# Pipeline fill reworked: token-bias add of the first two sequences on VectorE, first-sequence scores and masks in the ordinary stage, earlier v1 evacuation

A Trainium2 kernel in raw Bass, reviewed for correctness before it was run.

## The reference

~~~python
import numpy as np
import jax
import jax.numpy as jnp
def _softmax(x, axis=-1):
    return jax.nn.softmax(x, axis=axis)
def _gelu(x):
    return jax.nn.gelu(x, approximate=True)
def _silu(x):
    return jax.nn.silu(x)
def _sigmoid(x):
    return jax.nn.sigmoid(x)
def _layernorm(x, axis=-1, eps=1e-05):
    m = jnp.mean(x, axis=axis, keepdims=True)
    v = jnp.var(x, axis=axis, keepdims=True)
    return (x - m) / jnp.sqrt(v + eps)
def _scatter_add(tgt, idx, src, axis=0):
    return tgt.at[idx].add(src)
def _segment_sum(src, seg, n):
    return jax.ops.segment_sum(src, seg, n)
kernel_name = 'mk_lm_tower_d1_tok_ids1024_r4_6319af'
def setup_inputs(seed: int=0):
    np.random.seed(seed)
    _w = jnp.asarray
    def _rec_inputs():
        import jax
        import jax.numpy as jnp
        _rk = jax.random.key(seed)
        x = jax.random.randint(jax.random.fold_in(_rk, 1), (16, 512), 0, 12564, jnp.int32)
        return x
    x = _rec_inputs()
    def _L0_tok_setup():
        import jax, jax.numpy as jnp
        import numpy as np
        VOCAB = 50257
        NUM_DIM = 256
        BATCH = 4
        SEQ = 1024
        key = jax.random.key(seed)
        k_tok, k_w, k_b = jax.random.split(key, 3)
        tokens = jax.random.randint(k_tok, (BATCH, SEQ), 0, VOCAB)
        weight = jax.random.normal(k_w, (NUM_DIM, VOCAB), dtype=jnp.float32) * 0.02
        bias = jax.random.normal(k_b, (NUM_DIM,), dtype=jnp.float32) * 0.02
        return {'tokens': tokens, 'weight': weight, 'bias': bias}
    _L0_tok_all = _L0_tok_setup()
    _L0_tok_in = {k: v for k, v in _L0_tok_all.items() if k in ('weight', 'bias')}
    del _L0_tok_all
    def _L0_attn_setup():
        import jax, jax.numpy as jnp
        import numpy as np
        H = 16
        EPS = 1e-12
        def _l2norm(t):
            n = jnp.sqrt(jnp.sum(t * t, axis=-1, keepdims=True))
            return t / jnp.maximum(n, EPS)
        key = jax.random.key(seed)
        ks = jax.random.split(key, 7)
        B, L, D = (2, 512, 256)
        s = 0.02
        return {'x': jax.random.normal(ks[0], (B, L, D), dtype=jnp.float32), 'Wq': jax.random.normal(ks[1], (D, D), dtype=jnp.float32) * s, 'Wk': jax.random.normal(ks[2], (D, D), dtype=jnp.float32) * s, 'Wv': jax.random.normal(ks[3], (D, D), dtype=jnp.float32) * s, 'Wo': jax.random.normal(ks[4], (D, D), dtype=jnp.float32) * s, 'Wb': jax.random.normal(ks[5], (D, H), dtype=jnp.float32) * s, 'bb': jnp.zeros((H,), dtype=jnp.float32)}
    _L0_attn_all = _L0_attn_setup()
    _L0_attn_in = {k: v for k, v in _L0_attn_all.items() if k in ('Wq', 'Wk', 'Wv', 'Wo', 'Wb', 'bb')}
    del _L0_attn_all
    def _L0_ffn_setup():
        import jax, jax.numpy as jnp
        import numpy as np
        B, S, D = (8, 1024, 256)
        E, R, K = (6, 16, 2)
        key = jax.random.key(seed)
        ks = jax.random.split(key, 9)
        sc = 0.02
        return {'x': jax.random.normal(ks[0], (B, S, D), jnp.float32), 'base_W': jax.random.normal(ks[1], (D, D), jnp.float32) * sc, 'base_b': jax.random.normal(ks[2], (D,), jnp.float32) * sc, 'shared_A': jax.random.normal(ks[3], (R, D), jnp.float32) * sc, 'shared_B': jax.random.normal(ks[4], (D, R), jnp.float32) * sc, 'routed_A': jax.random.normal(ks[5], (E, R, D), jnp.float32) * sc, 'routed_B': jax.random.normal(ks[6], (E, D, R), jnp.float32) * sc, 'router_W': jax.random.normal(ks[7], (E, D), jnp.float32) * sc, 'router_b': jax.random.normal(ks[8], (E,), jnp.float32) * sc}
    _L0_ffn_all = _L0_ffn_setup()
    _L0_ffn_in = {k: v for k, v in _L0_ffn_all.items() if k in ('base_W', 'base_b', 'shared_A', 'shared_B', 'routed_A', 'routed_B', 'router_W', 'router_b')}
    del _L0_ffn_all
    return {'x': x, 'L0_tok_weight': _L0_tok_in['weight'], 'L0_tok_bias': _L0_tok_in['bias'], 'L0_attn_Wq': _L0_attn_in['Wq'], 'L0_attn_Wk': _L0_attn_in['Wk'], 'L0_attn_Wv': _L0_attn_in['Wv'], 'L0_attn_Wo': _L0_attn_in['Wo'], 'L0_attn_Wb': _L0_attn_in['Wb'], 'L0_attn_bb': _L0_attn_in['bb'], 'L0_ffn_base_W': _L0_ffn_in['base_W'], 'L0_ffn_base_b': _L0_ffn_in['base_b'], 'L0_ffn_shared_A': _L0_ffn_in['shared_A'], 'L0_ffn_shared_B': _L0_ffn_in['shared_B'], 'L0_ffn_routed_A': _L0_ffn_in['routed_A'], 'L0_ffn_routed_B': _L0_ffn_in['routed_B'], 'L0_ffn_router_W': _L0_ffn_in['router_W'], 'L0_ffn_router_b': _L0_ffn_in['router_b']}
def reference(x, L0_tok_weight, L0_tok_bias, L0_attn_Wq, L0_attn_Wk, L0_attn_Wv, L0_attn_Wo, L0_attn_Wb, L0_attn_bb, L0_ffn_base_W, L0_ffn_base_b, L0_ffn_shared_A, L0_ffn_shared_B, L0_ffn_routed_A, L0_ffn_routed_B, L0_ffn_router_W, L0_ffn_router_b):
    import jax
    import jax.numpy as jnp
    def _L0_tok_ref(tokens, weight, bias):
        import jax, jax.numpy as jnp
        import numpy as np
        VOCAB = 50257
        NUM_DIM = 256
        BATCH = 4
        SEQ = 1024
        table = weight.T
        return jnp.take(table, tokens, axis=0) + bias
    def _L0_attn_ref(x, Wq, Wk, Wv, Wo, Wb, bb):
        import jax, jax.numpy as jnp
        import numpy as np
        H = 16
        EPS = 1e-12
        def _l2norm(t):
            n = jnp.sqrt(jnp.sum(t * t, axis=-1, keepdims=True))
            return t / jnp.maximum(n, EPS)
        B, L, Dm = x.shape
        Dh = Dm // H
        q = (x @ Wq).reshape(B, L, H, Dh)
        k = (x @ Wk).reshape(B, L, H, Dh)
        v = (x @ Wv).reshape(B, L, H, Dh)
        beta = jax.nn.sigmoid(x @ Wb + bb)
        q = _l2norm(q)
        k = _l2norm(k)
        scores = jnp.einsum('blhd,bthd->bhlt', q, k)
        scores = scores * beta.transpose(0, 2, 1)[:, :, None, :]
        mask = jnp.tril(jnp.ones((L, L), dtype=scores.dtype))
        scores = scores * mask
        out = jnp.einsum('bhlt,bthe->blhe', scores, v).reshape(B, L, Dm)
        return out @ Wo
    def _L0_ffn_ref(x, base_W, base_b, shared_A, shared_B, routed_A, routed_B, router_W, router_b):
        import jax, jax.numpy as jnp
        import numpy as np
        B, S, D = (8, 1024, 256)
        E, R, K = (6, 16, 2)
        base_out = jax.lax.stop_gradient(jnp.einsum('bsi,oi->bso', x, base_W) + base_b)
        shared_out = jnp.einsum('bsr,or->bso', jnp.einsum('bsi,ri->bsr', x, shared_A), shared_B)
        logits = jnp.einsum('bsi,ei->bse', x, router_W) + router_b
        gate = jax.nn.softmax(logits, axis=-1)
        topk_w, topk_i = jax.lax.top_k(gate, K)
        sparse_w = jnp.sum(jax.nn.one_hot(topk_i, E, dtype=gate.dtype) * topk_w[..., None], axis=-2)
        sparse_w = sparse_w / (jnp.sum(sparse_w, axis=-1, keepdims=True) + 1e-06)
        h = jnp.einsum('bsi,eri->bser', x, routed_A)
        routed_outs = jnp.einsum('bser,eor->bseo', h, routed_B)
        routed_out = jnp.einsum('bseo,bse->bso', routed_outs, sparse_w)
        return base_out + shared_out + routed_out
    h = _L0_tok_ref(x, L0_tok_weight, L0_tok_bias)
    h = h + _L0_attn_ref(_layernorm(h, axis=-1), L0_attn_Wq, L0_attn_Wk, L0_attn_Wv, L0_attn_Wo, L0_attn_Wb, L0_attn_bb)
    h = h + _L0_ffn_ref(_layernorm(h, axis=-1), L0_ffn_base_W, L0_ffn_base_b, L0_ffn_shared_A, L0_ffn_shared_B, L0_ffn_routed_A, L0_ffn_routed_B, L0_ffn_router_W, L0_ffn_router_b)
    return h
_drawn_inputs = setup_inputs
def setup_inputs(seed=0):
    import zlib
    import numpy as np
    out = dict(_drawn_inputs(seed))
    spreads = {'L0_attn_bb': (0.0, 0.1)}
    factors = {'L0_ffn_base_b': 5.886,
     'L0_ffn_shared_A': 4.305,
     'L0_ffn_shared_B': 3.906,
     'L0_ffn_routed_A': 6.566,
     'L0_ffn_routed_B': 6.297,
     'L0_ffn_router_W': 8.0,
     'L0_ffn_router_b': 8.0}
    for name, (base, spread) in spreads.items():
        noise = np.random.default_rng([zlib.crc32(name.encode()), seed]).standard_normal(out[name].shape)
        drawn = base * np.exp(spread * noise) if base else spread * noise
        out[name] = jnp.asarray(drawn.astype(out[name].dtype))
    for name, factor in factors.items():
        out[name] = (out[name] * factor).astype(out[name].dtype)
    return out
~~~

## The kernel before

This version passed the check below.

Parts that the change does not touch are left out, as marked.

~~~python
import numpy as np
import concourse.bass as bass
from concourse import mybir
F32 = mybir.dt.float32
BF16 = mybir.dt.bfloat16
F32R = mybir.dt.float32r
U32 = mybir.dt.uint32
ALU = mybir.AluOpType
ACT = mybir.ActivationFunctionType
AX = mybir.AxisListType
P = 128
SEQS = 16
L = 512
T = L // P
D = 256
KH = D // P
H = 16
DH = D // H
HM = H // KH
PAIRS = H // 2
UNITS = 4
UH = H // UNITS
E = 6
R = 16
AR = E * R + R
NR = AR + E
BR = AR + 1
VZ = 48
EPS_LN = 1e-5
EPS_NORM2 = 1e-12 ** 2
LN_SCALE = 65536.0
ROOT_SCALE = 256.0
RANK_EPS = 1e-6
FRONT = ["q0", "q1", "k0", "k1", "v0", "v1", "n0", "v2", "v3", "n1", "t0", "t1", "t2", "t3"]
FRONT_ACT = [u for u in FRONT if u[0] != "n"]
NF, NFA = len(FRONT), len(FRONT_ACT)
GATE_STEPS = 12
KNORM_STEPS = 3
Q_ORDER = {"high": 0, "middle": 1, "low": 2}
K_ORDER = {"high": 2, "middle": 1, "low": 0}
Q_BLOCKS = [(0, 3, 0), (3, 2, 0), (5, 1, 0)]
K_BLOCKS = [(0, 3, 0), (3, 2, 1), (5, 1, 2)]
BLOCKS = 6
PARTS = 3
STACK_INCS = 16 * (len(Q_BLOCKS) + len(K_BLOCKS))
SR = DH * BLOCKS
class Seq:
    def __init__(self, j, offset):
        self.number = j * 2 + offset
        self.parity = offset % 2
        self.half = j + offset // 2
    def at(self, per_sequence, k):
        return self.number * per_sequence + k
    def at_half(self, per_sequence, k):
        return self.half * per_sequence + k
def is_first(seq):
    return isinstance(seq.number, int) and seq.number == 0
def wait_for(engine, semaphore, value):
    if isinstance(value, int) and value <= 0:
        return
    engine.wait_ge(semaphore, value)
def stand(engine, semaphore):
    engine.sem_inc(semaphore, 1)
def v_heads(buffer, t, pair, n):
    x = buffer[:, t, pair:pair + n, :].rearrange("p g (three d) -> p g three d", d=DH)
    return x[:, :, 0:3:2, :]
def steps(engine, run):
    def step(j, s, loop=False):
        stages = ((s + 2, Seq(j, s + 2)), (s + 1, Seq(j, s + 1)), (s, Seq(j, s)), (s - 1, Seq(j, s - 1)))
        run(*[seq if loop or 0 <= number < SEQS else None for number, seq in stages])
    for s in range(-2, 2):
        step(0, s)
    with engine.Fori(0, (SEQS - 4) // 2) as j:
        step(j, 2, True)
        step(j, 3, True)
    for s in range(SEQS - 2, SEQS + 1):
        step(0, s)
def build(nc, tokens, table, tok_bias, w_q, w_k, w_vb, bb, w_o, w_base, w_ar, w_b, router_b,
          ident_in, causal_in, headmask_in, order_in, scratch, out):
    from contextlib import ExitStack
    with ExitStack() as ctx:
        def sb(name, shape, dt=F32):
            return ctx.enter_context(nc.sbuf_tensor(name, shape, dt))
        def ps(name, shape):
            return ctx.enter_context(nc.psum_tensor(name, shape, F32))
        def sem(name):
            return ctx.enter_context(nc.semaphore(name))
        idx_all = sb("idx_all", [P, SEQS * T], U32)
        bias_tok = sb("bias_tok", [P, D])
        wq = [sb(f"wq_{part}", [P, KH, D], F32R) for part in ("high", "low")]
        wk = [sb(f"wk_{part}", [P, KH, D], F32R) for part in ("high", "low")]
        wvb = sb("wvb", [P, KH, D + H])
        bbeta = sb("bbeta", [P, H])
# ... lines 94 to 104 left out
        idx = sb("idx", [P, T], U32)
        rows = sb("rows", [P, T, D])
        h = [sb(f"h{i}", [P, T, D]) for i in range(2)]
        st1 = sb("st1", [P, T, 6])
# ... lines 109 to 259 left out
        LOADED = 16 * len(loads)
        with nc.Block() as block:
            @block.sync
            def _(sp):
                sp.dma_start(idx_all[:], tokens).then_inc(idx_loaded, 16)
                sp.dma_start(bias_tok[:], tok_bias.partition_broadcast(P)).then_inc(bias_loaded, 16)
                sp.dma_start(ident[:], ident_in).then_inc(ident_loaded, 16)
                for i, w in enumerate((w_q, w_k)):
# ... lines 268 to 270 left out
                def stack(a, x, part, low_ready, written, stacked, blocks):
# ... lines 272 to 276 left out
                    stand(sp, sp_stood)
                    wait_for(sp, scored, a.at(T * UNITS, -T * UNITS))
                    for block_, n, i in blocks:
                        sp.dma_start(stacked[DH * block_:DH * (block_ + n)].rearrange("p h k l -> p (h k l)"),
                                     parts[i:i + n].rearrange("i (d h) n -> (i d) (h n)", d=DH)) \
                          .then_inc(stack_landed[a.parity], 16)
                def run(n, a, b, c):
# ... lines 284 to 286 left out
                    if c:
                        if b:
                            sp.wait_ge(out_ready, c.at(T, T))
                            sp.dma_start(out_t[c.number], h2[c.parity][:]).then_inc(stored, 16)
                        else:
                            for t in range(T):
                                sp.wait_ge(out_ready, c.at(T, t + 1))
                                sp.dma_start(out_t[c.number][:, t, :], h2[c.parity][:, t, :]).then_inc(stored, 16)
                steps(sp, run)
                sp.wait_ge(stored, 16 * (SEQS - 1 + T))
            @block.gpsimd
            def _(pool):
                def gather(n):
                    nc.gpsimd.tensor_copy(idx[:], idx_all[:, bass.ds(n * T, T)]).then_inc(idx_copied, 1)
                    pool.wait_ge(idx_copied, n + 1)
                    stand(pool, pool_stood)
                    for t in range(T):
                        nc.gpsimd.indirect_dma_start(
                            out=rows[:, t, :], out_offset=None, in_=table,
                            in_offset=bass.IndirectOffsetOnAxis(ap=idx[:, t:t + 1], axis=0),
                        ).then_inc(gathered, 16)
                pool.wait_ge(idx_loaded, 16)
                gather(0)
                nc.gpsimd.memset(gate[:], 1.0)
                nc.gpsimd.memset(aw[:], 1.0).then_inc(pool_set, 1)
                pool.wait_ge(pool_set, 1)
                def low(a, part, order_of, mid_ready, low_ready):
                    pool.wait_ge(mid_ready, a.at(1, 1))
                    nc.gpsimd.tensor_tensor(part[:, order_of["low"], :, :], rest[:],
                                            part[:, order_of["middle"], :, :], ALU.subtract) \
                        .then_inc(low_ready, 1)
                def qsq_low(a, m):
                    pool.wait_ge(qsq_high_ready, a.at(KH, m + 1))
                    nc.gpsimd.tensor_tensor(qsq_part[1][:], rq[a.parity][:, m, :], qsq_part[0][:], ALU.subtract) \
                        .then_inc(qsq_low_ready, 1)
                def run(n, a, b, c):
                    if n:
                        wait_for(pool, h_ready, n.at(T, 0))
                        if not is_first(n):
                            gather(n.number)
                    if a:
                        low(a, qpart, Q_ORDER, qmid_ready, qlow_ready)
                    if n:
                        if is_first(n):
                            pool.wait_ge(bias_loaded, 16)
                        pool.wait_ge(gathered, n.at(16 * T, 16 * T))
                        for t in range(T):
                            nc.gpsimd.tensor_tensor(rows[:, t, :], rows[:, t, :], bias_tok[:],
                                                    ALU.add).then_inc(rows_ready, 1)
                    if a:
                        qsq_low(a, 0)
                        low(a, kpart, K_ORDER, kmid_ready, klow_ready)
                        qsq_low(a, 1)
                    if n:
                        pool.wait_ge(nmr1_ready, n.at(1, 1))
                        wait_for(pool, x_turned, n.at(KH, 0))
                        stand(pool, pool_stood)
                        for t in range(T // 2):
                            nc.gpsimd.tensor_scalar(xn[:, t, :], rows[:, t, :], rstd1[:, t:t + 1],
                                                    nmr1[:, t:t + 1], ALU.mult, ALU.add).then_inc(xn_ready, 1)
                    if a and is_first(a):
                        nc.gpsimd.memset(vz[0][:], 0.0)
                        nc.gpsimd.memset(vz[1][:], 0.0).then_inc(pad_set, 1)
                        pool.wait_ge(pad_set, 1)
                    if n:
                        if not is_first(n):
                            pool.wait_ge(x_out, n.at(KH, KH))
                            nc.gpsimd.tensor_tensor(xT_low[:], xT[:], xT_high[:], ALU.subtract) \
                                .then_inc(x_low_ready, 1)
                    if a:
                        pool.wait_ge(knorm, a.at(KNORM_STEPS, KNORM_STEPS))
                        wait_for(pool, oT_ready, a.at(T, -T))
                        for t in range(T):
                            v3 = vraw[:, t, 0:D].rearrange("p (g two d) -> p g two d", two=2, d=DH)
# ... lines 361 to 364 left out
                    if b:
                        pool.wait_ge(nmr2_ready, b.at(1, 1))
                        wait_for(pool, cps_ready, b.at(4, -2))
                        stand(pool, pool_stood)
                        for t in range(T // 2):
                            nc.gpsimd.tensor_scalar(yn[:, t, :], h2[b.parity][:, t, :], rstd2[:, t:t + 1],
                                                    nmr2[:, t:t + 1], ALU.mult, ALU.add).then_inc(yn_ready, 1)
                steps(pool, run)
            @block.scalar
            def _(act):
# ... lines 375 to 378 left out
                def ready(a, name):
                    act.wait_ge(front_ready, a.at(NF, FRONT.index(name) + 1))
                    return front[FRONT.index(name) % 2]
                def norm_q(a, m):
                    act.wait_ge(qn2_ready, a.at(KH, m + 1))
                    nc.scalar.activation(rq[a.parity][:, m, :], rq[a.parity][:, m, :], ACT.Ln, scale=LN_SCALE).then_inc(qln_done, 1)
                    act.wait_ge(qln_done, a.at(KH, m + 1))
                    nc.scalar.activation(rq[a.parity][:, m, :], rq[a.parity][:, m, :], ACT.Exp, scale=-0.5) \
                        .then_inc(rq_ready, 1)
                def take_v(a, t):
                    src = ready(a, f"v{t}")
                    wait_for(act, vz_ready, a.at(T, t + 1 - T))
# ... lines 391 to 430 left out
                def norm_1(n):
                    act.wait_ge(nmr1_ready, n.at(1, 1))
                    wait_for(act, x_turned, n.at(KH, 0))
                    for t in range(T // 2, T):
                        nc.scalar.activation(xn[:, t, :], rows[:, t, :], ACT.Identity,
                                             bias=nmr1[:, t:t + 1], scale=rstd1[:, t:t + 1]) \
                            .then_inc(xn_ready_act, 1)
                def run(n, a, b, c):
                    if a:
                        take_q(a, 0)
                        take_q(a, 1)
                        take_kT(a, 0)
                        middle(a, qpart[:, Q_ORDER["middle"]], qrest_ready, qmid_ready)
                    if c:
                        take_y(b, c, 0)
                    if a:
                        take_kT(a, 1)
                    if c:
                        take_y(b, c, 1)
                    if a:
                        take_v(a, 0)
                        qsq_high(a, 0)
                        middle(a, kpart[:, K_ORDER["middle"]], krest_ready, kmid_ready)
                        take_v(a, 1)
                    if c:
                        act.wait_ge(gating, c.at(GATE_STEPS, 3))
                        nc.scalar.activation(elog[:], lsub[:], ACT.Exp).then_inc(elog_ready, 1)
                    if n:
                        rstd_1(n)
                    if a:
                        qsq_high(a, 1)
                        take_v(a, 2)
                    if n:
                        norm_1(n)
                    if a:
                        take_v(a, 3)
                        norm_q(a, 0)
                    if n:
                        turned_out(n, 0)
                    if a:
                        take_k(a, 0)
                    if n:
# ... lines 473 to 493 left out
                    if n:
                        for t in range(T):
                            wait_for(act, h2_ready, n.at(T, -2 * T + t + 1))
                            nc.scalar.activation(h[n.parity][:, t, :], rows[:, t, :], ACT.Copy).then_inc(h_ready, 1)
                    if b:
                        act.wait_ge(nmr2_ready, b.at(1, 1))
# ... lines 500 to 506 left out
            def _(dve):
# ... lines 508 to 510 left out
                for i, w in enumerate((wq, wk)):
                    nc.vector.tensor_copy(w[0][:], w_raw[:, i]).then_inc(w_high_ready, 1)
                    dve.wait_ge(w_high_ready, i + 1)
                    nc.vector.tensor_tensor(w[1][:], w_raw[:, i], w[0][:], ALU.subtract).then_inc(w_split, 1)
                def mask(b, t, *units):
                    for u in units:
                        dve.wait_ge(scored, b.at(T * UNITS, UNITS * t + u + 1))
                        if u == 0:
                            wait_for(dve, oT_ready, b.at(T, t))
# ... lines 520 to 534 left out
                def residual1(b, t):
# ... lines 536 to 538 left out
                    nc.vector.tensor_tensor(h2[b.parity][:, t, :], tok[:], h[b.parity][:, t, :],
                                            ALU.add).then_inc(h2_ready, 1)
                    dve.wait_ge(h2_ready, b.at(T, t + 1))
                    nc.vector.bn_stats(st2[:, t, :], h2[b.parity][:, t, :]).then_inc(stats2, 1)
                def residual2(a, b, c, t):
# ... lines 544 to 547 left out
                    y = h2[c.parity][:, t, :]
                    nc.vector.tensor_tensor(y, ffn_bank(a, b, t), y, ALU.add).then_inc(out_ready, 1)
                def clamp_q(a, m):
                    name = f"n{m}"
# ... lines 552 to 554 left out
                def gate_a(c):
                    dve.wait_ge(cps_ready, c.at(4, 3))
                    r = cps[:, 0:T * NR].rearrange("p (t n) -> p t n", n=NR)
                    nc.vector.tensor_tensor(logit[:], r[:, :, AR:NR], brouter[:].unsqueeze(1).broadcast_to([P, T, E]),
                                            ALU.add).then_inc(gating, 1)
                    dve.wait_ge(gating, c.at(GATE_STEPS, 1))
                    nc.vector.tensor_reduce(lmax[:], logit[:], AX.X, ALU.max).then_inc(gating, 1)
# ... lines 562 to 569 left out
                def gate_rank(c):
# ... lines 571 to 576 left out
                    nc.vector.tensor_reduce(rank[:].rearrange("p t i -> p (t i)"),
                                            above[:].rearrange("p t i a j -> p (t i) (a j)"), AX.X, ALU.add) \
                        .then_inc(gating, 1)
                def gate_b(c):
                    dve.wait_ge(gating, c.at(GATE_STEPS, 6))
                    dve.wait_ge(elog_ready, c.at(1, 1))
                    nc.vector.scalar_tensor_tensor(esel[:], rank[:], 1.5, elog[:], ALU.is_lt, ALU.mult) \
                        .then_inc(gating, 1)
                    nc.vector.tensor_reduce(eall[:], elog[:], AX.X, ALU.add)
                    dve.wait_ge(gating, c.at(GATE_STEPS, 7))
                    nc.vector.tensor_reduce(esum[:], esel[:], AX.X, ALU.add).then_inc(gating, 1)
                    dve.wait_ge(gating, c.at(GATE_STEPS, 8))
                    nc.vector.scalar_tensor_tensor(gden[:], eall[:], RANK_EPS, esum[:], ALU.mult, ALU.add) \
                        .then_inc(gating, 1)
                    dve.wait_ge(gating, c.at(GATE_STEPS, 9))
# ... lines 592 to 602 left out
                def knorm_v(a):
                    dve.wait_ge(front_out, a.at(NFA, NFA))
                    nc.vector.tensor_reduce(kn2[:].rearrange("p t (k h) -> p (t k) h", k=KH),
                                            ksq.rearrange("p t (k d h) -> p (t k) h d", k=KH, d=DH), AX.X, ALU.add) \
                        .then_inc(kn2_done, 1)
                    dve.wait_ge(kn2_done, a.at(1, 1))
                    nc.vector.tensor_scalar(kn2c[:], kn2[:], EPS_NORM2, None, ALU.max).then_inc(knorm, 1)
                def beta_of(a):
                    dve.wait_ge(ez_ready, a.at(1, 1))
                    nc.vector.tensor_scalar(ez1[:], ez[:], 1.0, None, ALU.add).then_inc(beta_steps, 1)
                    dve.wait_ge(beta_steps, a.at(2, 1))
                    nc.vector.reciprocal(beta[:], ez1[:]).then_inc(beta_steps, 1)
                def v_factor(a):
                    dve.wait_ge(beta_steps, a.at(2, 2))
                    dve.wait_ge(rk_ready, a.at(1, 1))
                    nc.vector.scalar_tensor_tensor(vscale[:], beta[:], ROOT_SCALE, rk[:], ALU.mult, ALU.mult) \
                        .then_inc(knorm, 1)
                def remainder(a, src, part, high, slot_free, rest_ready, done):
                    dve.wait_ge(front_out, a.at(NFA, done))
                    wait_for(dve, slot_free[0], slot_free[1])
                    nc.vector.tensor_tensor(rest[:], src[:], part[:, high, :, :], ALU.subtract).then_inc(rest_ready, 1)
                def shift(seq, mean_var, rstd, rstd_ready, nmr, nmr_ready):
                    dve.wait_ge(rstd_ready, seq.at(1, 1))
                    nc.vector.scalar_tensor_tensor(nmr[:], mean_var[:, :, 0], -1.0, rstd[:], ALU.mult, ALU.mult) \
                        .then_inc(nmr_ready, 1)
                def stats_1(n):
                    for t in range(T):
                        dve.wait_ge(rows_ready, n.at(T, t + 1))
                        last = nc.vector.bn_stats(st1[:, t, :], rows[:, t, :])
                    last.then_inc(stats1, 1)
                    dve.wait_ge(stats1, n.at(1, 1))
                    stand(dve, vec_stood)
                    for t in range(T):
                        last = nc.vector.bn_aggr(mv1[:, t, :], st1[:, t, :])
                    last.then_inc(var1_ready, 1)
                def var_2(b):
                    dve.wait_ge(stats2, b.at(T, T))
                    stand(dve, vec_stood)
                    for t in range(T):
                        last = nc.vector.bn_aggr(mv2[:, t, :], st2[:, t, :])
                    last.then_inc(var2_ready, 1)
                def beta_logits(a):
                    dve.wait_ge(front_out, a.at(NFA, FRONT_ACT.index("v3") + 1))
                    nc.vector.tensor_tensor(zb[:], vraw[:, :, D:D + H], bbeta[:].unsqueeze(1).broadcast_to([P, T, H]),
                                            ALU.add).then_inc(knorm, 1)
                def run_draining(b, c):
                    mask(b, 1, 0)
                    attn_out(b, 0)
                    mask(b, 1, 1)
                    state_out(b, 0)
                    mask(b, 1, 2, 3)
                    mask(b, 2, 0)
                    attn_out(b, 1)
                    state_out(b, 1)
                    mask(b, 2, 1)
                    residual1(b, 0)
                    mask(b, 2, 2, 3)
                    gate_a(c)
                    mask(b, 3, 0)
                    attn_out(b, 2)
                    state_out(b, 2)
                    mask(b, 3, 1)
                    residual1(b, 1)
                    mask(b, 3, 2, 3)
                    gate_rank(c)
                    residual1(b, 2)
# ... lines 669 to 671 left out
                    residual1(b, 3)
                    var_2(b)
                    shift(b, mv2, rstd2, rstd2_ready, nmr2, nmr2_ready)
                    for t in range(T):
                        residual2(None, b, c, t)
                def run(n, a, b, c):
                    if b and not a:
                        return run_draining(b, c)
                    if a and is_first(a):
                        dve.wait_ge(x_out, KH)
                        nc.vector.tensor_tensor(xT_low[:], xT[:], xT_high[:], ALU.subtract).then_inc(x_low_ready, 1)
                        dve.wait_ge(loaded, LOADED)
                        dve.wait_ge(pool_set, 1)
                        nc.vector.tensor_copy(headmask_r[:], headmask[:]).then_inc(headmask_ready, 1)
                    if a:
                        remainder(a, qT[a.parity], qpart, Q_ORDER["high"], (klow_ready, a.at(1, 0)), qrest_ready,
                                  FRONT_ACT.index("q1") + 1)
                    if b:
                        if is_first(b):
                            mask(b, 0, 0, 1, 2, 3)
                        mask(b, 1, 0)
                        attn_out(b, 0)
                        mask(b, 1, 1)
                        state_out(b, 0)
                        mask(b, 1, 2, 3)
                    if a:
                        remainder(a, kT, kpart, K_ORDER["high"], (qlow_ready, a.at(1, 1)), krest_ready,
                                  FRONT_ACT.index("k1") + 1)
                    if n:
                        stats_1(n)
                    if b:
                        mask(b, 2, 0)
                        attn_out(b, 1)
                        state_out(b, 1)
                        mask(b, 2, 1, 2, 3)
                    if a:
                        clamp_q(a, 0)
                    if b:
# ... lines 710 to 716 left out
                    if b:
                        mask(b, 3, 0)
                        attn_out(b, 2)
                        state_out(b, 2)
                        mask(b, 3, 1, 2, 3)
                        residual1(b, 1)
                    if a:
                        clamp_q(a, 1)
                    if c:
                        gate_b(c)
                    if b:
                        attn_out(b, 3)
                    if c:
                        gate_c(c)
                    if b:
                        residual1(b, 2)
                    if a:
                        beta_logits(a)
                    if b:
                        residual1(b, 3)
                        var_2(b)
                    if a and b:
                        mask(a, 0, 0, 1)
                    if c:
                        residual2(a, b, c, 0)
                    if a:
                        knorm_v(a)
                    if c:
                        residual2(a, b, c, 1)
                    if a:
                        beta_of(a)
                        v_factor(a)
                    if b:
                        shift(b, mv2, rstd2, rstd2_ready, nmr2, nmr2_ready)
                    if a and b:
                        mask(a, 0, 2)
                    if c:
                        residual2(a, b, c, 2)
                    if a and b:
                        mask(a, 0, 3)
                    if c:
                        residual2(a, b, c, 3)
                steps(dve, run)
            @block.tensor
            def _(pe):
                pe.wait_ge(ident_loaded, 16)
                def front_bank(a, name):
                    u = FRONT.index(name)
                    before = FRONT[u - 2]
                    lap = 0 if u >= 2 else -1
                    if before[0] == "n":
                        wait_for(pe, qn2_ready, a.at(KH, int(before[1]) + 1 + lap * KH))
                    else:
                        wait_for(pe, front_out, a.at(NFA, FRONT_ACT.index(before) + 1 + lap * NFA))
                    return front[u % 2]
                def n_x(n, a, k):
                    if a:
# ... lines 774 to 783 left out
                    mm.then_inc(x_turned, 1)
                def a_qk(a, name, w, m):
                    dst = front_bank(a, f"{name}{m}")
                    if is_first(a):
                        pe.wait_ge(w_split, 2)
                    pe.wait_ge(x_out, a.at(KH, KH))
                    products = ((0, xT_high), (1, xT_high), (0, xT_low))
                    for i, (w_part, x) in enumerate(products):
                        if i == len(products) - 1:
                            pe.wait_ge(x_low_ready, a.at(1, 1))
                        for k in range(KH):
                            mm = nc.tensor.matmul(dst[:], w[w_part][:, k, m * P:m * P + P], x[:, k, :],
                                                  start=(k == 0 and i == 0),
                                                  stop=(k == KH - 1 and i == len(products) - 1))
                    mm.then_inc(front_ready, 1)
                def a_v(a, t):
                    dst = front_bank(a, f"v{t}")
                    if is_first(a):
                        pe.wait_ge(loaded, LOADED)
                    for k in range(KH):
# ... lines 804 to 806 left out
                def a_norm(a, m):
                    dst = front_bank(a, f"n{m}")
                    if is_first(a):
                        pe.wait_ge(headmask_ready, 1)
                    pe.wait_ge(qsq_low_ready, a.at(KH, m + 1))
# ... lines 812 to 814 left out
                def a_k(n, a, t):
# ... lines 816 to 822 left out
                    mm.then_inc(front_ready, 1)
                def b_scores(b, t, u):
                    if t == 0 and u == 0:
                        pe.wait_ge(stack_landed[b.parity], b.at_half(STACK_INCS, STACK_INCS))
                    wait_for(pe, masked, b.at(T * UNITS, UNITS * t + u - 1))
                    for i in range(UH):
                        m, head = divmod(u * UH + i, HM)
# ... lines 830 to 832 left out
                def b_heads(b, t):
                    pe.wait_ge(vz_ready, b.at(T, t + 1))
                    pe.wait_ge(masked, b.at(T * UNITS, UNITS * (t + 1)))
                    wait_for(pe, attn_ready, b.at(T, t))
                    if t:
# ... lines 838 to 908 left out
                def c_low(a, b, c, t):
                    pe.wait_ge(cps_out, c.at(3, 3))
                    nc.tensor.matmul(ffn_bank(a, b, t), awT[:, t * P:t * P + P], wb[:], start=False, stop=True,
                                     skip_group_check=bool(b and not a)).then_inc(ffn_ready, 1)
                def c_ffn(a, b, c, t):
                    if t % 2 == 0:
# ... lines 915 to 917 left out
                def run_draining(b, c):
                    b_scores(b, 1, 0)
                    b_scores(b, 1, 1)
                    b_heads(b, 0)
                    b_state(b, 0)
                    c_y(b, c, 0)
                    b_scores(b, 1, 2)
                    c_y(b, c, 1)
                    b_scores(b, 1, 3)
                    b_scores(b, 2, 0)
                    c_lowrank(c, (0, 1))
                    b_heads(b, 1)
                    b_state(b, 1)
                    b_scores(b, 2, 1)
                    c_lowrank(c, (2, 3))
                    b_project(b, 0)
                    b_scores(b, 2, 2)
                    c_base(None, b, c, 0)
                    b_scores(b, 2, 3)
                    b_scores(b, 3, 0)
                    c_base(None, b, c, 1)
                    b_heads(b, 2)
                    b_state(b, 2)
                    b_scores(b, 3, 1)
                    b_project(b, 1)
                    b_scores(b, 3, 2)
                    c_base(None, b, c, 2)
                    b_scores(b, 3, 3)
                    b_project(b, 2)
                    b_heads(b, 3)
# ... lines 948 to 952 left out
                def run_last(c):
                    c_y(None, c, 0)
                    c_y(None, c, 1)
                    c_lowrank(c, range(T))
                    pe.wait_ge(out_ready, c.at(T, 0))
                    for t in range(T):
                        c_base(None, None, c, t)
                    c_turn(c)
                    for t in range(T):
                        c_low(None, None, c, t)
                def run(n, a, b, c):
                    if b and not a:
                        return run_draining(b, c)
                    if c and not b:
                        return run_last(c)
                    if a:
                        a_qk(a, "q", wq, 0)
                        a_qk(a, "q", wq, 1)
                    if b and is_first(b):
                        a_qk(a, "k", wk, 0)
                        for u in range(UNITS):
                            b_scores(b, 0, u)
                    if b:
                        b_heads(b, 0)
                        b_scores(b, 1, 0)
                    if a and not (b and is_first(b)):
                        a_qk(a, "k", wk, 0)
                    if b:
                        b_scores(b, 1, 1)
                        b_state(b, 0)
                    if c:
                        c_y(b, c, 0)
                    if a:
                        a_qk(a, "k", wk, 1)
                    if b:
                        b_scores(b, 1, 2)
                    if c:
                        c_y(b, c, 1)
                    if b:
                        b_scores(b, 1, 3)
                    if a:
                        a_v(a, 0)
                    if b:
                        b_heads(b, 1)
                        b_state(b, 1)
                        b_scores(b, 2, 0)
                    if c:
                        c_lowrank(c, (0, 1))
                    if b:
                        b_scores(b, 2, 1)
                    if c:
                        c_lowrank(c, (2, 3))
                    if b:
                        b_scores(b, 2, 2)
                        b_project(b, 0)
                    if a:
                        a_v(a, 1)
                    if b:
                        b_scores(b, 2, 3)
                    if a:
                        a_norm(a, 0)
                        a_v(a, 2)
                    if b:
                        b_heads(b, 2)
                        b_state(b, 2)
                        b_scores(b, 3, 0)
                    if b:
                        b_scores(b, 3, 1)
                        b_project(b, 1)
                    if a:
                        a_v(a, 3)
                    if b:
                        b_scores(b, 3, 2)
                    if a:
                        a_norm(a, 1)
                    if b:
                        b_scores(b, 3, 3)
                    if n:
                        n_x(n, a, 0)
                    if b:
                        b_heads(b, 3)
                        b_project(b, 2)
                    if a:
                        a_k(n, a, 0)
                    if n:
                        n_x(n, a, 1)
                    if c:
                        c_turn(c)
                    if b:
                        b_project(b, 3)
                    if a and b:
                        b_scores(a, 0, 0)
                    if a:
                        a_k(n, a, 1)
                        a_k(n, a, 2)
                    if a and b:
                        b_scores(a, 0, 1)
                    if c:
                        c_ffn(a, b, c, 0)
                    if a:
                        a_k(n, a, 3)
                    if c:
                        c_ffn(a, b, c, 1)
                    if a and b:
                        b_scores(a, 0, 2)
                    if c:
                        c_ffn(a, b, c, 2)
                    if a and b:
                        b_scores(a, 0, 3)
                    if c:
                        c_ffn(a, b, c, 3)
                steps(pe, run)
def kernel(x, L0_tok_weight, L0_tok_bias, L0_attn_Wq, L0_attn_Wk, L0_attn_Wv, L0_attn_Wo, L0_attn_Wb,
           L0_attn_bb, L0_ffn_base_W, L0_ffn_base_b, L0_ffn_shared_A, L0_ffn_shared_B, L0_ffn_routed_A,
           L0_ffn_routed_B, L0_ffn_router_W, L0_ffn_router_b):
    import concourse.bacc as bacc
    from concourse.bass_utils import run_bass_kernel_spmd
    def row(v):
        return np.asarray(v).reshape(-1)
    def by_dimension(w):
        return np.asarray(w).reshape(D, KH, HM, DH).transpose(0, 1, 3, 2).reshape(D, D)
    base_b = np.asarray(L0_ffn_base_b)[None, :]
    i, j = np.arange(E)[:, None], np.arange(E)[None, :]
    head = np.arange(P) // DH
    arrays = {
        "tokens": np.asarray(x).reshape(SEQS * T, P).T,
# ... lines 1079 to 1098 left out
    args = [nc.dram_tensor(name, a.shape, U32 if name == "tokens_in" else mybir.dt.from_np(a.dtype),
                           kind="ExternalInput").ap() for name, a in arrays.items()]
    result = nc.dram_tensor("result", (SEQS * L, D), F32, kind="ExternalOutput").ap()
    scratch = nc.dram_tensor("scratch", (2, 2, PARTS, P, KH * L), BF16, kind="Internal").ap()
    build(nc, *args, scratch, result)
    r = run_bass_kernel_spmd(nc, [arrays], core_ids=[0])
    return r.results[0]["result"].reshape(SEQS, L, D)
~~~

## The change

The change shortens the start of the software pipeline. For sequences 0 and 1 the token bias is added on VectorE inside `stats_1`, one row tile at a time as its gather arrives, so the layernorm statistics no longer wait for GpSimd. The first sequence's `t = 0` scores and masks move into the step that prepares its q and k, as for every other sequence, so the special cases at the head of the next step go away. ScalarE also takes `v1` before the k split for the first sequence, freeing its front bank sooner.

~~~diff
--- before.py
+++ after.py
@@ -54,8 +54,10 @@
     def at_half(self, per_sequence, k):
         return self.half * per_sequence + k
 def is_first(seq):
     return isinstance(seq.number, int) and seq.number == 0
+def adds_bias_early(seq):
+    return isinstance(seq.number, int) and seq.number < 2
 def wait_for(engine, semaphore, value):
     if isinstance(value, int) and value <= 0:
         return
     engine.wait_ge(semaphore, value)
@@ -325,11 +327,9 @@
                         if not is_first(n):
                             gather(n.number)
                     if a:
                         low(a, qpart, Q_ORDER, qmid_ready, qlow_ready)
-                    if n:
-                        if is_first(n):
-                            pool.wait_ge(bias_loaded, 16)
+                    if n and not adds_bias_early(n):
                         pool.wait_ge(gathered, n.at(16 * T, 16 * T))
                         for t in range(T):
                             nc.gpsimd.tensor_tensor(rows[:, t, :], rows[:, t, :], bias_tok[:],
                                                     ALU.add).then_inc(rows_ready, 1)
@@ -449,10 +449,13 @@
                         take_y(b, c, 1)
                     if a:
                         take_v(a, 0)
                         qsq_high(a, 0)
+                        if is_first(a):
+                            take_v(a, 1)
                         middle(a, kpart[:, K_ORDER["middle"]], krest_ready, kmid_ready)
-                        take_v(a, 1)
+                        if not is_first(a):
+                            take_v(a, 1)
                     if c:
                         act.wait_ge(gating, c.at(GATE_STEPS, 3))
                         nc.scalar.activation(elog[:], lsub[:], ACT.Exp).then_inc(elog_ready, 1)
                     if n:
@@ -626,8 +629,13 @@
                     nc.vector.scalar_tensor_tensor(nmr[:], mean_var[:, :, 0], -1.0, rstd[:], ALU.mult, ALU.mult) \
                         .then_inc(nmr_ready, 1)
                 def stats_1(n):
                     for t in range(T):
+                        if adds_bias_early(n):
+                            dve.wait_ge(bias_loaded, 16)
+                            dve.wait_ge(gathered, n.at(16 * T, 16 * (t + 1)))
+                            nc.vector.tensor_tensor(rows[:, t, :], rows[:, t, :], bias_tok[:],
+                                                    ALU.add).then_inc(rows_ready, 1)
                         dve.wait_ge(rows_ready, n.at(T, t + 1))
                         last = nc.vector.bn_stats(st1[:, t, :], rows[:, t, :])
                     last.then_inc(stats1, 1)
                     dve.wait_ge(stats1, n.at(1, 1))
@@ -686,10 +694,8 @@
                     if a:
                         remainder(a, qT[a.parity], qpart, Q_ORDER["high"], (klow_ready, a.at(1, 0)), qrest_ready,
                                   FRONT_ACT.index("q1") + 1)
                     if b:
-                        if is_first(b):
-                            mask(b, 0, 0, 1, 2, 3)
                         mask(b, 1, 0)
                         attn_out(b, 0)
                         mask(b, 1, 1)
                         state_out(b, 0)
@@ -734,9 +740,9 @@
                         beta_logits(a)
                     if b:
                         residual1(b, 3)
                         var_2(b)
-                    if a and b:
+                    if a:
                         mask(a, 0, 0, 1)
                     if c:
                         residual2(a, b, c, 0)
                     if a:
@@ -747,13 +753,13 @@
                         beta_of(a)
                         v_factor(a)
                     if b:
                         shift(b, mv2, rstd2, rstd2_ready, nmr2, nmr2_ready)
-                    if a and b:
+                    if a:
                         mask(a, 0, 2)
                     if c:
                         residual2(a, b, c, 2)
-                    if a and b:
+                    if a:
                         mask(a, 0, 3)
                     if c:
                         residual2(a, b, c, 3)
                 steps(dve, run)
@@ -967,16 +973,12 @@
                         return run_last(c)
                     if a:
                         a_qk(a, "q", wq, 0)
                         a_qk(a, "q", wq, 1)
-                    if b and is_first(b):
-                        a_qk(a, "k", wk, 0)
-                        for u in range(UNITS):
-                            b_scores(b, 0, u)
                     if b:
                         b_heads(b, 0)
                         b_scores(b, 1, 0)
-                    if a and not (b and is_first(b)):
+                    if a:
                         a_qk(a, "k", wk, 0)
                     if b:
                         b_scores(b, 1, 1)
                         b_state(b, 0)
@@ -1039,26 +1041,26 @@
                     if c:
                         c_turn(c)
                     if b:
                         b_project(b, 3)
-                    if a and b:
+                    if a:
                         b_scores(a, 0, 0)
                     if a:
                         a_k(n, a, 1)
                         a_k(n, a, 2)
-                    if a and b:
+                    if a:
                         b_scores(a, 0, 1)
                     if c:
                         c_ffn(a, b, c, 0)
                     if a:
                         a_k(n, a, 3)
                     if c:
                         c_ffn(a, b, c, 1)
-                    if a and b:
+                    if a:
                         b_scores(a, 0, 2)
                     if c:
                         c_ffn(a, b, c, 2)
-                    if a and b:
+                    if a:
                         b_scores(a, 0, 3)
                     if c:
                         c_ffn(a, b, c, 3)
                 steps(pe, run)
~~~

## The check

The check is the build for the chip, then a run in the instruction-level simulator with its race detector on. The run must end, and the outputs must be finite and agree with the reference within bounds. The ways it can end:

A. it passes
B. a data race: two accesses to the same memory (SBUF, PSUM or DRAM) that nothing orders, a PSUM bank conflict among them
C. a semaphore race: a wait that different increments can meet, or an increment or clear that is not ordered with a wait and can change what the wait sees
D. deadlock or hang: instructions wait on each other for ever, whether the build finds the cycle, the simulator stops, or the run times out
E. NaN or inf turns up in an output or on the way
F. wrong values: finite, but they differ from the reference by more than the check allows
G. a read of memory that was never written or still holds another tile's data, or an access out of bounds
H. the build refuses the kernel: no space, an operand or instruction that the hardware rules do not allow, or a check of the builder such as low-precision accumulation
I. the chip stops the program with an error

## The review, before the run

**Steps.** Stage `n` runs alone at s=-2 (n=0). At s=-1 the step holds n=1 and a=0; at s=0 it holds n=2, a=1, b=0. In the loop `seq.number` is an expression, so `adds_bias_early` is false there, which is right because n starts at 4.

**Gather to VectorE (least trusted).** `gather` issues four indirect DMAs back to back, each with `.then_inc(gathered, 16)` and no wait between them. The old consumer waited once for the whole batch: `pool.wait_ge(gathered, n.at(16 * T, 16 * T))`, that is 64 or 128. The new consumer uses `dve.wait_ge(gathered, n.at(16 * T, 16 * (t + 1)))`: 16, 32, 48, 64 for n=0 and 80, 96, 112, 128 for n=1.

At 16, up to four DMAs are outstanding on one semaphore. The Trainium skill's DMA page says each GpSimd-issued DMA posts sixteen separate +1s, one per SDMA engine, that nothing orders the engines, and that DMAs sharing a semaphore can fill each other's count. So `gathered >= 16` can be met by increments of tiles 1 to 3 while `rows[:, 0, :]` is still landing. Only the last wait of each batch (64, 128) is unambiguous. VectorE then reads and rewrites a tile that its own DMA may still be writing.

Nothing else orders DMA t before the add of tile t: `bias_loaded` belongs to another transfer, and `rows_ready` is raised by the add itself. The surrounding code avoids this pattern. `idx_loaded`, `bias_loaded` and `ident_loaded` are separate, `stack_landed` is split by parity, and its visible wait is for the full `STACK_INCS`. If the simulator completes one queue in order, values may still be right in that run, but a detector that asks which increments can meet the wait should object.

**`rows_ready`.** VectorE raises it to 8 over n=0 and n=1; GpSimd adds four per sequence from n=2. GpSimd reaches n=2 only after `pool.wait_ge(nmr1_ready, n.at(1, 1))` for n=1, which follows VectorE's waits up to 8. Safe.

**`rows` reuse.** `gather(1)` follows `wait_for(pool, h_ready, n.at(T, 0))`, value 4. ScalarE's copies follow `nmr1_ready`, and so follow VectorE's add and `bn_stats`. GpSimd's later read of `rows` waits for `nmr1_ready`. Its dropped `bias_loaded` wait is covered through the same chain. Safe.

**Scores at s=-1.** `b_scores(a, 0, 0)` waits for `stack_landed[0]`. SP's stack wait on `scored` is 16·0−16, which is skipped. The low parts come from GpSimd `low`, ahead of its `nmr1_ready` wait. The `masked` waits are -1, 0, 1, 2, and VectorE masks units 0 and 1 before `knorm_v`. Unit 1's score follows `a_k` 1 and 2, whose visible bank waits do not need `knorm_v`. Unit 2's score follows `a_k` 3. No cycle found.

**Scores at s=0.** `b_heads(b, 0)` needs `masked >= 4`, supplied at s=-1, and `mask(b, 1, 0)` needs `scored >= 5`. Sixteen scores and sixteen masks per sequence still hold. For a=0, `mask` skips its `oT_ready` wait, since its value is 0. The causal mask is covered by `dve.wait_ge(loaded, LOADED)`.

**ScalarE `take_v(a, 1)`.** `v1` needs the bank that `k1` left, and `take_kT(a, 1)` comes earlier. `front_out` keeps its order and each branch takes `v1` once. The k middle does not feed `v1`. Safe.

**Shapes and numerics.** The add has the same operands and fp32 dtype on all 128 partitions. No new buffer or bank is introduced.

Chances: A 17%, B 12%, C 62%, D 4%, E 1%, F 2%, G 1%, H 1%, I 0%.

Forecast: C

## The result

The version failed with a semaphore race.

~~~text
SemaphoreRace: DVE (I-1405) waits for semaphore $105 gathered >= 16, which can be met by Pool (I-233) (incremented it to 16) and also by Pool (I-242) (incremented it to 64): on hardware the wait may pass after either.
~~~

## The repair

A later version passed the same check. Against the failing version:

~~~diff
--- before.py
+++ after.py
@@ -626,19 +626,19 @@
                     nc.vector.tensor_tensor(rest[:], src[:], part[:, high, :, :], ALU.subtract).then_inc(rest_ready, 1)
                 def shift(seq, mean_var, rstd, rstd_ready, nmr, nmr_ready):
                     dve.wait_ge(rstd_ready, seq.at(1, 1))
                     nc.vector.scalar_tensor_tensor(nmr[:], mean_var[:, :, 0], -1.0, rstd[:], ALU.mult, ALU.mult) \
                         .then_inc(nmr_ready, 1)
                 def stats_1(n):
                     for t in range(T):
                         if adds_bias_early(n):
                             dve.wait_ge(bias_loaded, 16)
-                            dve.wait_ge(gathered, n.at(16 * T, 16 * (t + 1)))
+                            dve.wait_ge(gathered, n.at(16 * T, 16 * T))
                             nc.vector.tensor_tensor(rows[:, t, :], rows[:, t, :], bias_tok[:],
                                                     ALU.add).then_inc(rows_ready, 1)
                         dve.wait_ge(rows_ready, n.at(T, t + 1))
                         last = nc.vector.bn_stats(st1[:, t, :], rows[:, t, :])
                     last.then_inc(stats1, 1)
                     dve.wait_ge(stats1, n.at(1, 1))
                     stand(dve, vec_stood)
                     for t in range(T):
                         last = nc.vector.bn_aggr(mv1[:, t, :], st1[:, t, :])
~~~

## Why

**The fault.** The faulty line is in `stats_1`: `dve.wait_ge(gathered, n.at(16 * T, 16 * (t + 1)))`. It treats `gathered` as a count of tiles that land in order. With T = 4 the waits are 16, 32, 48, 64 for sequence 0 and 80, 96, 112, 128 for sequence 1.

**What the producer does.** `gather` loops over t and issues four `indirect_dma_start` calls, each with `.then_inc(gathered, 16)` on the same semaphore. Nothing waits between them, so all four may be in flight together. A total of 16 therefore does not say which transfer supplied it.

**The message, counted out.** `gathered >= 16` is `n.at(64, 16)` with n.number = 0 and t = 0, the first wait of sequence 0. The tool names two Pool instructions that can meet it. I-233 brought the count to 16 in the simulated order. I-242 brought it to 64, so by count it is the fourth of the batch in that order, taken here to be the gather of t = 3.

Had early engine completions of the later DMAs filled the count, it could have made 16 before the first DMA had fully landed. VectorE would then have gone on to add the bias into `rows[:, 0, :]`, although that tile had not fully landed.

No other line orders DMA t before the add of tile t. `bias_loaded` belongs to another transfer, and `rows_ready` is raised by the add itself. In the code shown, the earlier version asked for no partial total: GpSimd waited once per sequence with `n.at(16 * T, 16 * T)`, which needs all four.

**The repair.** One line changes, to `dve.wait_ge(gathered, n.at(16 * T, 16 * T))`. Sequence 0 now waits for 64 and sequence 1 for 128, at every t. Sixty-four is the sum of the four increments of the first batch, so no proper subset can reach it.

The next batch cannot fill the gap. `gather(1)` stands behind `wait_for(pool, h_ready, n.at(T, 0))`, which is 4. ScalarE raises `h_ready` for sequence 0 only after `norm_1` has waited for `nmr1_ready`, which depends on statistics of all four tiles.

This cures the fault and does not merely quiet the check: every add now follows the landing of its own tile. The price is that the first add can no longer start when only its own gather has arrived. The waits at t = 1 to 3 repeat the one at t = 0.

**Lines that have nothing to do with it.** The repair leaves the moved `b_scores(a, 0, u)` and `mask(a, 0, ...)`, the two `take_v(a, 1)` branches and the move of the bias add to VectorE as they were, and that version passed. None of them had to change for this failure to go away.

**Not settled.** One message is shown. By the same arithmetic the waits at 32, 48, 80, 96 and 112 are ambiguous too, but no report names them. Whether the simulated values were wrong is not shown. One semaphore per tile would keep the per-tile overlap; that form was not run.

## On a chip

Yes, it could do harm on a chip: the Trainium skill's DMA page says a GpSimd-issued DMA posts sixteen separate +1s from engines that finish independently, and reports stale data on trn2 where two in-flight DMAs shared one semaphore. Here VectorE could add the bias to bytes of tile 0 that had not landed, and the late bytes could then overwrite the sum and leave values without bias. This rests on that page and the code; no chip run of this kernel is shown.

## The review in hindsight

The review was right on both the line and the letter. The deciding step was to compare the old batch wait with the new partial one against the producer's loop: "each with `.then_inc(gathered, 16)` and no wait between them". It then listed the values 16 to 64 and 80 to 128 and concluded that "Only the last wait of each batch (64, 128) is unambiguous", which is exactly the value the repair adopts.

It also separated a semaphore race from wrong values, noting that an in-order run might still give right numbers. Its clearances of the moved scores, the masks, `rows_ready` and the `take_v` order agree with the repaired version, which kept all of those lines and passed. One gap is small: it did not say outright why a total of 64 cannot be met early by the next batch, although its `rows` reuse paragraph on `gather(1)` and `h_ready` holds the reason.

## What to carry to other kernels

When a change splits one wait for a batch of DMAs into a wait per piece, check whether the pieces share a semaphore and may be in flight together. If they do, no total short of the batch's full total says that a given piece has landed. Either wait for the total, as the repair does, or give each in-flight piece its own semaphore, as the DMA page of the Trainium skill advises. Check as well that the next batch cannot fill a gap in the full total, or in a piece's own count; holding its issue until that wait has passed, as here, is enough.
